# A change to a kernel

A Trainium2 kernel in Tile. Each change is traced through the code before it is run; then its result is given, and at the end why.

## The inputs

From the reference program:

~~~python
kernel_name = 'mk_vit_tower_d2_tok_img256_9cb0e7'
~~~

The reference program's inputs, by name, type and shape:

~~~text
x: float32 [4, 3, 224, 224]
L0_tok_ln1_g: float32 [192]
L0_tok_ln1_b: float32 [192]
L0_tok_W1: float32 [192, 256]
L0_tok_b1: float32 [256]
L0_tok_ln2_g: float32 [256]
L0_tok_ln2_b: float32 [256]
L0_tok_Wp1: float32 [256, 256]
L0_tok_bp1: float32 [256]
L0_tok_lnp_g: float32 [256]
L0_tok_lnp_b: float32 [256]
L0_tok_Wp2: float32 [256, 256]
L0_tok_bp2: float32 [256]
L0_attn_gamma: float32 [256]
L0_attn_beta: float32 [256]
L0_attn_Wq: float32 [256, 256]
L0_attn_Wk: float32 [256, 256]
L0_attn_Wv: float32 [256, 256]
L0_attn_Wg: float32 [256, 256]
L0_attn_bg: float32 [256]
L0_attn_Wo: float32 [256, 256]
L0_attn_bo: float32 [256]
L0_ffn_router_w1: float32 [256, 128]
L0_ffn_router_b1: float32 [128]
L0_ffn_router_w2: float32 [128, 6]
L0_ffn_router_b2: float32 [6]
L0_ffn_expert_w1: float32 [6, 256, 256]
L0_ffn_expert_b1: float32 [6, 256]
L0_ffn_expert_w2: float32 [6, 256, 256]
L0_ffn_expert_b2: float32 [6, 256]
L0_ffn_expert_w3: float32 [6, 256, 256]
L0_ffn_expert_b3: float32 [6, 256]
L1_attn_W_qkv: float32 [256, 768]
L1_attn_b_qkv: float32 [768]
L1_attn_W_out: float32 [256, 256]
L1_attn_b_out: float32 [256]
L1_ffn_sW1: float32 [256, 256]
L1_ffn_sb1: float32 [256]
L1_ffn_sW2: float32 [256, 128]
L1_ffn_sb2: float32 [128]
L1_ffn_sW3: float32 [128, 256]
L1_ffn_sb3: float32 [256]
L1_ffn_eW1: float32 [4, 256, 128]
L1_ffn_eb1: float32 [4, 128]
L1_ffn_eW2: float32 [4, 128, 64]
L1_ffn_eb2: float32 [4, 64]
L1_ffn_eW3: float32 [4, 64, 256]
L1_ffn_eb3: float32 [4, 256]
L1_ffn_gW: float32 [256, 4]
L1_ffn_gb: float32 [4]
~~~

## The kernel

This version passes the check below. Parts that the changes do not touch are left out, as marked.

~~~python
import math
from contextlib import ExitStack
import concourse.bass as bass
import concourse.tile as tile
from concourse import mybir
from concourse.masks import make_identity
from concourse._compat import with_exitstack
F32 = mybir.dt.float32
I32 = mybir.dt.int32
AF = mybir.ActivationFunctionType
ALU = mybir.AluOpType
AX = mybir.AxisListType
P = 128
TT = 112
NI = 4
TPI = 7
NT = NI * TPI
SEQ = TPI * TT
TOK = NI * SEQ
REP = 3
D = 256
# ... lines 22 to 26 left out
GT = 4
GN = GT * TT
HALF = SEQ // 2
E0 = 6
E1 = 4
BLK = 256
NBLK = (2 * TOK - E0) // BLK + E0
NEARLY = -(-(2 * 2 * SEQ - E0 * (BLK - 1)) // BLK)
QMAX = -(-TOK // BLK)
CAP = QMAX * BLK
DUMMY = E0 * CAP
XROWS = DUMMY + BLK
EW = 6 * D + 4
# ... lines 40 to 42 left out
def tile_vit_tower(ctx: ExitStack, tc: tile.TileContext, a: dict, out: bass.AP):
    nc = tc.nc
    const = ctx.enter_context(tc.tile_pool(name="const", bufs=1))
    res = ctx.enter_context(tc.tile_pool(name="res", bufs=1))
    small = ctx.enter_context(tc.tile_pool(name="small", bufs=3))
    layer0 = ctx.enter_context(ExitStack())
    wts = layer0.enter_context(tc.tile_pool(name="wts", bufs=1))
    psum = ctx.enter_context(tc.tile_pool(name="psum", bufs=7, space=bass.MemoryType.PSUM))
    psum_s = ctx.enter_context(tc.tile_pool(name="psum_s", bufs=1, space=bass.MemoryType.PSUM))
# ... lines 52 to 80 left out
    for n in (E0, E1):
# ... lines 82 to 86 left out
    before = const.tile([TT, TT], F32, tag="before", name="before")
# ... lines 88 to 91 left out
    base0 = const.tile([TT, E0], F32, tag="base0", name="base0")
    for e in range(E0):
        nc.vector.memset(base0[:, e : e + 1], float(CAP * e))
    NQ = QMAX * E0
    table = const.tile([1, 4, NQ], F32, tag="table", name="table")
    for q in range(QMAX):
        nc.vector.memset(table[:, 0, q * E0 : (q + 1) * E0], float(BLK * q))
    by_e = table.rearrange("r k (q e) -> r k q e", e=E0)
    for e in range(E0):
        for k, v in ((1, CAP * e - DUMMY), (2, EW * e), (3, D * e)):
# ... lines 102 to 114 left out
    rows = {}
    plan = []
    def want(key, src, n, width=P):
        rows[key] = sum(k for _, k, _ in plan)
# ... lines 119 to 127 left out
    want("eb1_0", a["L0_ffn_expert_b1"].rearrange("e (r p) -> (e r) p", p=P), 2 * E0)
    want("eb2_0", a["L0_ffn_expert_b2"].rearrange("e (r p) -> (e r) p", p=P), 2 * E0)
    want("eb1_1", a["L1_ffn_eb1"], E1)
    want("eb2_1", a["L1_ffn_eb2"].rearrange("(r i) k -> r (i k)", i=2), E1 // 2)
# ... lines 132 to 138 left out
    cols = const.tile([P, nrows], F32, tag="cols", name="cols")
    def col(key, i=0, n=P):
        return cols[:n, rows[key] + i : rows[key] + i + 1]
    def col2(key):
        return cols[:, rows[key] : rows[key] + 2]
    def spread(pool, key, src, eng=nc.gpsimd):
        n = src.shape[0]
        t = pool.tile([TT, n], F32, tag=key, name=key)
        eng.dma_start(out=t, in_=src.partition_broadcast(TT))
        return t
    def weight(pool, key, src, p=P, eng=nc.sync):
        k, n = src.shape
        t = pool.tile([p, k // p, n], F32, tag=key, name=key)
        eng.dma_start(out=t, in_=src.rearrange("(c p) n -> p c n", p=p))
        return t
    attention = ctx.enter_context(ExitStack())
    attw = attention.enter_context(tc.tile_pool(name="attw", bufs=1, side="right"))
    vT = attw.tile([P, 2, TOK], F32, tag="vT", name="vT")
    norm = [None]
    attr = attention.enter_context(tc.tile_pool(name="attr", bufs=2, side="right"))
    front = ctx.enter_context(ExitStack())
    tokw = front.enter_context(tc.tile_pool(name="tokw", bufs=2, side="right"))
    tok = ctx.enter_context(ExitStack())
    tokp = tok.enter_context(tc.tile_pool(name="tok", bufs=1))
# ... lines 163 to 165 left out
    for b in range(NI):
# ... lines 167 to 172 left out
    nc.scalar.dma_start(out=ln1[:1], in_=a["L0_tok_ln1_g"].unsqueeze(0))
    nc.scalar.dma_start(out=ln1[1:], in_=a["L0_tok_ln1_b"].unsqueeze(0))
# ... lines 175 to 177 left out
    dram = ctx.enter_context(tc.tile_pool(name="dram", bufs=1, space=bass.MemoryType.DRAM))
    xrows = dram.tile([XROWS, D], F32, tag="xrows", name="xrows")
    yrows = dram.tile([XROWS, D], F32, tag="yrows", name="yrows")
    b1 = spread(tokp, "b1", a["L0_tok_b1"])
# ... lines 182 to 189 left out
    Wk = weight(attw, "Wk", a["L0_attn_Wk"])
    Wv = weight(attw, "Wv", a["L0_attn_Wv"])
    bo = spread(attw, "bo", a["L0_attn_bo"])
    Wq = weight(attw, "Wq", a["L0_attn_Wq"])
    Wg = weight(attw, "Wg", a["L0_attn_Wg"])
    Wo = weight(attw, "Wo", a["L0_attn_Wo"])
    rw1 = weight(wts, "rw1", a["L0_ffn_router_w1"])
    rw2 = wts.tile([P, E0], F32, tag="rw2", name="rw2")
    nc.sync.dma_start(out=rw2, in_=a["L0_ffn_router_w2"])
    rb2 = spread(wts, "rb2", a["L0_ffn_router_b2"])
# ... lines 200 to 252 left out
    def mm_rows(tiles, xT, w, name, chunks=2):
        pm = ps_tile(name)[:TT].rearrange("p (t d) -> p t d", t=2)
        for i, t in enumerate(tiles):
# ... lines 256 to 260 left out
    def over(vec, n):
        return vec.unsqueeze(1).to_broadcast([TT, n, vec.shape[1]])
# ... lines 263 to 267 left out
    pT = tokp.tile([P, 2, NI * HP, HP], F32, tag="pT", name="pT")
    def turn_patches(k):
        for c in range(2):
# ... lines 271 to 278 left out
            nc.scalar.copy(
                pT[:, c, :, k * GT : (k + 1) * GT],
                pt[:, :GN].rearrange("p (w q) -> p q w", w=GT),
# ... lines 282 to 320 left out
    def patch_scales(st):
# ... lines 322 to 330 left out
        nc.vector.tensor_tensor(
            rr, v.unsqueeze(1).to_broadcast([TT, 4, HP]),
            mod4.unsqueeze(2).to_broadcast([TT, 4, HP]), ALU.mult,
# ... lines 334 to 344 left out
    with tc.manual_schedule(engines={mybir.EngineType.DVE, mybir.EngineType.PE}):
# ... lines 346 to 366 left out
        nc.vector.tensor_copy(cols, pc[:, :nrows])
    pTf = pT.rearrange("p c q w -> p c (q w)")
    def added(pm_of, dst, bias, stats, scale=None):
# ... lines 370 to 373 left out
        for two in halves(range(GT)):
# ... lines 375 to 379 left out
            else:
                for i, j in enumerate(two):
# ... lines 382 to 401 left out
    def turned_rows(xn, func, g, b):
        xT = tokw.tile([P, 2, GN], F32, tag=f"xT{g}", name=f"xT{g}")
# ... lines 404 to 439 left out
    def top2(lg, n, E, w):
        def b(x):
            return x.unsqueeze(2).to_broadcast([TT, n, E])
# ... lines 443 to 446 left out
        rk = rank[E][:TT].unsqueeze(1).to_broadcast([TT, n, E])
# ... lines 448 to 478 left out
    def centred_weights():
# ... lines 480 to 483 left out
        nc.vector.tensor_tensor(
            qkw, qkw, mean.unsqueeze(3).to_broadcast([P, 2, 2, D]), ALU.subtract
# ... lines 486 to 490 left out
        nc.vector.tensor_tensor(
            qkb, qkb, meanb.unsqueeze(2).to_broadcast([TT, 2, D]), ALU.subtract
# ... lines 493 to 524 left out
    keys = layer0.enter_context(tc.tile_pool(name="keys", bufs=1, reuse_waits="tile"))
# ... lines 526 to 528 left out
    att = ctx.enter_context(ExitStack())
    attm = att.enter_context(tc.tile_pool(name="attm", bufs=2, reuse_waits="tile"))
# ... lines 531 to 535 left out
    qTs, gates, atts, oTs, sums, rows0, turned0, logits0, picked, mixed = ({} for _ in range(10))
    pqs, pgs = {}, {}
    scatters = []
    def q_mm(s, o):
        if s >= NI:
# ... lines 541 to 548 left out
    def q_copy(s, o):
        if s >= NI:
# ... lines 551 to 553 left out
        for i, pq in enumerate(pqs.pop((s, o))):
            nc.scalar.copy(qTs[s][:, o, i * HALF : (i + 1) * HALF], pq)
    def gate_mm(s, o):
        pgs[s, o] = [
            mm_t(
                HALF, Wg, slice(o * P, (o + 1) * P),
                lambda c: mT[:, c, s * SEQ + i * HALF :][:, :HALF], "pg",
            )
            for i in range(2)
        ]
    def gate_act(s, o):
        gate = gates[s, o] = attr.tile([P, SEQ], F32, tag="gate", name="gate")
        for i, pg in enumerate(pgs.pop((s, o))):
            nc.scalar.activation(
                gate[:, i * HALF : (i + 1) * HALF], pg, AF.Tanh, bias=bgh[:, o : o + 1], scale=0.5
            )
    def products(s, o, ts=range(NI)):
        if s >= NI:
            return
        if s not in atts:
            atts[s] = small.tile([P, 2, NI], F32, tag="part", name="part")
# ... lines 575 to 580 left out
    def weights_of_images(s):
        pl = psum_s.tile([P, 512], F32, tag="pss", name="pl")
        nc.tensor.matmul(
            pl[:, : 2 * NI], headmask, atts[s].rearrange("p o t -> p (o t)"),
            start=True, stop=True,
        )
        plv = pl[:, : 2 * NI].rearrange("p (o t) -> p o t", t=NI)
        w = atts[s] = small.tile([P, 2, NI], F32, tag="att", name="att")
        mx = small.tile([P, 2], F32, tag="mx0", name="mx0")
        nc.vector.tensor_reduce(mx, plv, AX.X, ALU.max)
        nc.vector.tensor_tensor(w, plv, mx.unsqueeze(2).to_broadcast([P, 2, NI]), ALU.subtract)
        nc.scalar.activation(w, w, AF.Exp, scale=scale)
        nc.vector.tensor_reduce(mx, w, AX.X, ALU.add)
        nc.vector.reciprocal(mx, mx)
        nc.vector.scalar_tensor_tensor(
            w, w, 0.5, mx.unsqueeze(2).to_broadcast([P, 2, NI]), ALU.mult, ALU.mult
        )
# ... lines 598 to 605 left out
    def values(s, o, n0, n, ts=range(1, NI)):
        acc = oTs[s][:, o, n0 : n0 + n]
        for t in ts:
            nc.vector.scalar_tensor_tensor(
                acc, vT[:, o, t * SEQ + n0 : t * SEQ + n0 + n], atts[s][:, o, t : t + 1], acc,
                ALU.mult, ALU.add,
            )
        if NI - 1 in ts:
            nc.vector.scalar_tensor_tensor(
                acc, gates[s, o][:, n0 : n0 + n], 1.0, acc, ALU.add, ALU.mult
            )
    def attended(s, two):
        if s not in sums:
            sums[s] = [
                small.tile([TT, TPI], F32, tag=tag, name=tag) for tag in ("nm7", "ss7", "r7")
            ]
        nm, ss, r = sums[s]
        pm = mm_rows(two, lambda c, j: oTs[s][:, c, cut(j, 1)], Wo, "pwo")
        for i, j in enumerate(two):
            ht = h[:, s * TPI + j, :]
            nc.vector.scalar_tensor_tensor(
                ht, pm[:, i, :], 1.0, ht, ALU.mult, ALU.add, accum_out=nm[:, j : j + 1]
            )
        part = nm[:, two[0] : two[-1] + 1]
        nc.vector.tensor_scalar(part, part, -1.0 / D, None, ALU.mult)
        for j in two:
            nc.scalar.activation(
                junk, h[:, s * TPI + j, :], AF.Square, bias=nm[:, j : j + 1],
                accum_out=ss[:, j : j + 1],
            )
    def scales_of(u):
        b, j0, n = u
        nm, ss, r = (x[:, j0 : j0 + n] for x in sums[b])
        nc.scalar.activation(r, ss, AF.Sqrt, scale=1.0 / D, bias=eps[:TT])
    def shifts_of(u):
        b, j0, n = u
        nm, ss, r = (x[:, j0 : j0 + n] for x in sums[b])
        nc.vector.reciprocal(r, r)
        nc.vector.tensor_tensor(nm, nm, r, ALU.mult)
    def rows_of_part(u, both=False):
# ... lines 646 to 652 stand in the diff
            if both and j % 2:
                nc.vector.tensor_scalar(dst, src, v, m, ALU.mult, ALU.add)
            else:
                nc.scalar.activation(dst, src, AF.Identity, scale=v, bias=m)
    def pieces(u):
        b, j0, n = u
        return [(k, min(GT, n - k)) for k in range(0, n, GT)]
    def turn_part(u, both=False):
        b, j0, n = u
        def put(c, pt):
            dst = xT[:, c, cut(k, m)]
            if both and c:
                nc.vector.tensor_copy(dst, pt)
            else:
                nc.scalar.copy(dst, pt)
        xT = turned0[u] = route.tile([P, 2, SEQ], F32, tag="xT0", name="xT0")
        for k, m in pieces(u):
            transposed(rows0[b][:, j0 + k : j0 + k + m], m, put)
    def router(u):
        xT = turned0[u]
        rT = turned0[u] = route.tile([P, SEQ], F32, tag="rT0", name="rT0")
        for k, m in pieces(u):
            nc.scalar.activation(
                rT[:, cut(k, m)],
                mm_t(m * TT, rw1, slice(0, P), lambda c: xT[:, c, cut(k, m)], "pr"),
                AF.Relu, bias=col("router_b1"),
            )
    def router_logits(u):
        b, j0, n = u
        rT = turned0.pop(u)
        pr = psum_s.tile([P, 512], F32, tag="pss", name="plg")
        for j in range(n):
            nc.tensor.matmul(
                pr[:TT, j * E0 : (j + 1) * E0], rT[:, cut(j, 1)], rw2, start=True, stop=True
            )
        logits0[u] = pr[:TT, : n * E0].rearrange("p (j e) -> p j e", e=E0)
    running = [None]
    def choose(u):
        b, j0, n = u
        def t7(tag, *shape):
            return small.tile([TT, *shape], F32, tag=tag, name=tag)
        def wide(x):
            return x.unsqueeze(2).to_broadcast([TT, n, E0])
        rk = rank[E0][:TT].unsqueeze(1).to_broadcast([TT, n, E0])
        lg = t7("lg7", n, E0)
        nc.vector.tensor_tensor(lg, logits0.pop(u), over(rb2, n), ALU.add)
        m = t7("m7", n)
        nc.vector.tensor_reduce(m, lg, AX.X, ALU.max)
        nc.vector.tensor_tensor(lg, lg, wide(m), ALU.subtract)
        sel = t7("sel7", 2, n, E0)
        nc.vector.scalar_tensor_tensor(sel[:, 0], lg, 0.0, rk, ALU.is_equal, ALU.mult)
        nc.vector.tensor_reduce(m, sel[:, 0], AX.X, ALU.max)
        nc.vector.tensor_tensor(sel[:, 0], sel[:, 0], wide(m), ALU.is_equal)
        left = t7("left7", n, E0)
        nc.vector.scalar_tensor_tensor(left, sel[:, 0], -1e30, lg, ALU.mult, ALU.add)
        second = t7("second7", n)
        nc.vector.tensor_reduce(second, left, AX.X, ALU.max)
        nc.vector.tensor_tensor(sel[:, 1], left, wide(second), ALU.is_equal)
        nc.vector.tensor_tensor(sel[:, 1], sel[:, 1], rk, ALU.mult)
        nc.vector.tensor_reduce(m, sel[:, 1], AX.X, ALU.max)
        nc.vector.tensor_tensor(sel[:, 1], sel[:, 1], wide(m), ALU.is_equal)
        tiles = t7("tiles7", n + 1, E0)
        if running[0] is None:
            nc.vector.memset(tiles[:, 0, :], 0.0)
        else:
            nc.vector.tensor_copy(tiles[:, 0, :], running[0])
        nc.vector.tensor_tensor(tiles[:, 1:, :], sel[:, 0], sel[:, 1], ALU.add)
        if n == 7:
            odd = tiles.rearrange("p (k i) e -> p k i e", i=2)
            nc.vector.tensor_tensor(odd[:, :, 1], odd[:, :, 1], odd[:, :, 0], ALU.add)
            for k in (0, 4):
                nc.vector.tensor_tensor(
                    tiles[:, k + 2 : k + 4], tiles[:, k + 2 : k + 4], over(tiles[:, k + 1], 2),
                    ALU.add,
                )
            nc.vector.tensor_tensor(tiles[:, 4:], tiles[:, 4:], over(tiles[:, 3], 4), ALU.add)
        else:
            for j in range(n):
                nc.vector.tensor_tensor(tiles[:, j + 1], tiles[:, j + 1], tiles[:, j], ALU.add)
        running[0] = tiles[:, n, :]
        picked[u] = sel, tiles
        mixed[u] = lg, second
    def count(u):
        b, j0, n = u
        sel, tiles = picked[u]
        pc = psum_s.tile([P, 512], F32, tag="pss", name="pcount")
        out_ = pc[:TT, : n * E0]
        for k in range(2):
            nc.tensor.matmul(
                out_, before, sel[:, k].rearrange("p j e -> p (j e)"), start=(k == 0), stop=False
            )
        nc.tensor.matmul(
            out_, allones, tiles[:, :n, :].rearrange("p j e -> p (j e)"), start=False, stop=True
        )
        picked[u] = sel, out_.rearrange("p (j e) -> p j e", e=E0)
    def send(u):
        b, j0, n = u
        t0 = b * TPI + j0
        sel, before_ = picked.pop(u)
        at = small.tile([TT, n, E0], F32, tag="at7", name="at7")
        nc.vector.tensor_tensor(at, before_, over(base0, n), ALU.add)
        nc.vector.tensor_tensor(
            sel, sel, at.unsqueeze(1).to_broadcast([TT, 2, n, E0]), ALU.mult
        )
        place = small.tile([TT, 2, n], F32, tag="place7", name="place7")
        nc.vector.tensor_reduce(place, sel, AX.X, ALU.add)
        nc.vector.tensor_copy(pos[:, :, t0 : t0 + n], place)
        for j in range(n):
            for k in range(2):
                put = nc.gpsimd.indirect_dma_start(
                    out=xrows[:, :],
                    out_offset=bass.IndirectOffsetOnAxis(
                        ap=pos[:, k, t0 + j : t0 + j + 1], axis=0
                    ),
                    in_=rows0[b][:, j0 + j, :], in_offset=None,
                )
                tc.declare_no_dep(put.ins, group="scatter", reason="distinct rows")
                tc.add_to_no_dep_group("scatter", put.ins)
                if b >= 2:
                    tc.declare_no_dep(put.ins, group="early block", reason="distinct rows")
                    tc.add_to_no_dep_group("late scatter", put.ins)
                scatters.append(put.ins.name)
    def rows_in_all():
        often = small.tile([TT, QMAX, E0], F32, tag="often", name="often", bufs=1)
        nc.vector.tensor_copy(often, running[0].unsqueeze(1).to_broadcast([TT, QMAX, E0]))
# ... lines 778 to 812 left out
    def later_blocks():
        pn = rows_in_all()
        used = small.tile([NQ, 1], F32, tag="used", name="used", bufs=1)
        nc.vector.tensor_tensor(used, pn, tcol[:, 0:1], ALU.is_gt)
        nc.vector.tensor_tensor(used, used, taken, ALU.subtract)
        metas[1] = meta_of(used, numbered(used), NBLK - NEARLY)
# ... lines 819 to 822 left out
    def mix2(u):
        b, j0, n = u
        lg, second = mixed[u]
        z = small.tile([TT, n], F32, tag="z7", name="z7")
        nc.vector.tensor_reduce(z, lg, AX.X, ALU.add)
        nc.vector.reciprocal(z, z)
        nc.vector.scalar_tensor_tensor(second, second, 1.0, z, ALU.subtract, ALU.mult)
        nc.scalar.activation(second, second, AF.Exp)
    def mix3(u):
        b, j0, n = u
        t0 = b * TPI + j0
        lg, second = mixed.pop(u)
        first = wk[:, 0, t0 : t0 + n]
        z = small.tile([TT, n], F32, tag="z7", name="z7")
        nc.vector.tensor_scalar(z, second, 1.0, None, ALU.add)
        nc.vector.reciprocal(first, z)
        nc.vector.tensor_tensor(wk[:, 1, t0 : t0 + n], second, first, ALU.mult)
# ... lines 840 to 852 left out
    def keys_values(g):
        t0 = groups[g][0]
        at = cut(t0, GT)
# ... lines 856 to 862 left out
        for w, dst in ((Wk, kT), (Wv, vT)):
            for o in range(2):
                nc.scalar.copy(
                    dst[:, o, at],
                    mm_t(GN, w, slice(o * P, (o + 1) * P), lambda c: mT[:, c, at], "pkv"),
                )
            if dst is kT and g + 1 < len(groups):
                second_rows(g + 1, stats)
        ht = h[:, t0 : t0 + GT, :]
        nc.vector.tensor_tensor(ht, ht, over(bo, GT), ALU.add)
    with tc.manual_schedule(engines=by_hand):
        second_rows(0, second_norm(0))
        tokenize(len(groups))
        keys_values(0)
        tokenize(len(groups) + 1)
        for g in range(1, len(groups)):
            keys_values(g)
            if g == 1:
                for o in range(2):
                    q_mm(0, o)
                    q_copy(0, o)
            t, rest = divmod((g + 1) * GT, TPI)
            if rest < GT and g + 1 < len(groups):
                for o in range(2):
                    products(0, o, [t - 1])
    front.close()
    route = attention.enter_context(
        tc.tile_pool(name="route", bufs=1, side="right", reuse_waits="tile")
    )
    junk = route.tile([TT, D], F32, tag="junk", name="junk")
    with tc.manual_schedule(engines=by_hand):
        for s in range(NI - 1):
            u = (s - 1, 0, TPI) if s else None
            past = (s - 2, 0, TPI) if s >= 2 else None
# ... lines 897 to 902 stand in the diff
                    products(0, o, [NI - 1])
            else:
                products(s, 1, range(2))
            if u:
# ... lines 907 to 923 stand in the diff
            if past:
                mix2(past)
            if u:
                choose(u)
                count(u)
            q_mm(s + 1, 1)
            q_copy(s + 1, 1)
            values(s, 1, 0, SEQ, range(1, 3))
            if u:
                send(u)
            if past:
                mix3(past)
            values(s, 1, 0, SEQ, range(3, NI))
            products(s + 1, 0, range(2))
            for k, two in enumerate(halves(range(TPI))):
                attended(s, two)
                if k < 2:
                    products(s + 1, 0, [2 + k])
            if s == 2:
                early_blocks()
    ewf, work, scattered = [None], [None], len(scatters)
    own, rowof, inT, hid2, h1s = ({} for _ in range(5))
    def meta(k, i):
        return metas[0][0:1, k, i : i + 1] if i < NEARLY else (
            metas[1][0:1, k, i - NEARLY : i - NEARLY + 1]
        )
    def load(i):
        if i >= NBLK:
            return
        row = rowof[i] = nc.sync.value_load(meta(0, i), min_val=0, max_val=DUMMY)
        x = inT[i] = work[0].tile([P, 2, D], F32, tag="xb", name="xb", bufs=4)
        get = nc.sync.dma_start(
            out=x, in_=xrows[bass.ds(row, BLK), :].rearrange("(t p) d -> p t d", p=P)
        )
        if i < NEARLY:
            tc.declare_no_dep(get.ins, group="late scatter", reason="distinct rows")
            tc.add_to_no_dep_group("early block", get.ins)
        for name in scatters[: scattered if i < NEARLY else None]:
            tc.add_manual_dep(
                get.ins, name,
                mybir.DependencyInfo(
                    mybir.DependencyClass.Sync, mybir.DependencyReason.DATA
                ),
                reason="rows scattered",
            )
    def own_weights(i):
# ... lines 970 to 976 stand in the diff
            return
        x = inT.pop(i)
        pt = ps_tile("ptb").rearrange("p (c n) -> p c n", c=2)
        for c in range(2):
            for t in range(2):
                nc.tensor.transpose(
                    pt[:, c, t * P : (t + 1) * P], x[:, t, c * P : (c + 1) * P], ident
                )
        xT = inT[i] = work[0].tile([P, 2, BLK], F32, tag="xTb", name="xTb")
        nc.scalar.copy(xT, pt)
    def hidden(i, k):
        w = own[i]
        src = inT.pop(i) if k == 0 else h1s.pop(i)
        wm = w[:, k * 2 * D : (k + 1) * 2 * D].rearrange("p (c n) -> p c n", c=2)
        dst = work[0].tile([P, 2, BLK], F32, tag=f"hb{k}", name=f"hb{k}")
        for o in range(2):
            pm = ps_tile("pb")[:, :BLK]
            for c in range(2):
                nc.tensor.matmul(
                    pm, wm[:, c, o * P : (o + 1) * P], src[:, c, :],
                    start=(c == 0), stop=(c == 1),
                )
            b = w[:, 6 * D + 2 * k + o : 6 * D + 2 * k + o + 1]
            if o == 0 or i < NEARLY:
                nc.scalar.activation(dst[:, o, :], pm, AF.Relu, bias=b)
            else:
                nc.vector.tensor_scalar(dst[:, o, :], pm, b, 0.0, ALU.add, ALU.max)
        (hid2 if k else h1s)[i] = dst
    def rows_back(i):
        src, w = hid2.pop(i), own.pop(i)
        wm = w[:, 4 * D : 6 * D].rearrange("p (c n) -> p c n", c=2)
        pm = ps_tile("pyb").rearrange("p (t d) -> p t d", t=2)
        for t in range(2):
            for c in range(2):
                nc.tensor.matmul(
                    pm[:, t, :], src[:, c, t * P : (t + 1) * P], wm[:, c, :],
                    start=(c == 0), stop=(c == 1),
                )
        off = nc.vector.value_load(meta(2, i), min_val=0, max_val=(E0 - 1) * D)
        y = work[0].tile([P, 2, D], F32, tag="yb", name="yb")
        nc.vector.tensor_tensor(
            y, pm, eb3[:, bass.ds(off, D)].unsqueeze(1).to_broadcast([P, 2, D]), ALU.add
        )
        put = nc.sync.dma_start(
            out=yrows[bass.ds(rowof.pop(i), BLK), :].rearrange("(t p) d -> p t d", p=P), in_=y
        )
        tc.declare_no_dep(put.ins, group="fetched", reason="other rows")
    s = NI - 1
    past, u, ua, ub = (s - 2, 0, TPI), (s - 1, 0, TPI), (s, 0, GT), (s, GT, TPI - GT)
    rest = (GN, SEQ - GN)
    with tc.manual_schedule(engines=by_hand):
        scales_of(u)
        gate_mm(s, 0)
        gate_mm(s, 1)
# ... lines 1031 to 1145 stand in the diff
            mix3(v)
    assert NEARLY == 7
    attention.close()
    w1p = ctx.enter_context(tc.tile_pool(name="w1p", bufs=1, side="right", reuse_waits="tile"))
    Wqkv = weight(w1p, "Wqkv", a["L1_attn_W_qkv"])
# ... lines 1151 to 1177 stand in the diff
    lina = linear.enter_context(
        tc.tile_pool(name="lina", bufs=2, side="right", reuse_waits="tile")
    )
    xas = [lina.tile([TT, GT, XW], F32, tag=f"xa{i}", name=f"xa{i}", bufs=1) for i in range(4)]
    for xa in xas:
        nc.gpsimd.memset(xa[:, :, D : D + 2], 1.0)
    xTs, qTs, uks, qks, sums, gs, kvos, stats, ys = ({} for _ in range(9))
    def fetch(u):
        if u >= len(units):
            return
        b, j0, n = units[u]
        y = ys[u] = lina.tile([TT, GT, 2, D], F32, tag="ys", name="ys", bufs=3)
        for j in range(n):
            for k in range(2):
                t = b * TPI + j0 + j
                got = nc.gpsimd.indirect_dma_start(
                    out=y[:, j, k, :], out_offset=None, in_=yrows[:, :],
                    in_offset=bass.IndirectOffsetOnAxis(ap=pos[:, k, t : t + 1], axis=0),
                )
                tc.add_to_no_dep_group("fetched", got.ins)
    def stats_one(u, j):
        if u >= len(units) or j >= units[u][2]:
            return
        b, j0, n = units[u]
        t = b * TPI + j0 + j
        for k in range(2):
            nc.vector.scalar_tensor_tensor(
                h[:, t, :], ys[u][:, j, k, :], wk[:, k, t : t + 1], h[:, t, :],
                ALU.mult, ALU.add,
            )
        if j == 0:
# ... lines 1209 to 1212 left out
        nc.vector.bn_stats(st[:, j, :], h[:, b * TPI + j0 + j, :])
        nc.vector.bn_aggr(mv[:, j, :], st[:, j, :])
    def normalise(u):
# ... lines 1216 to 1218 left out
        t0 = b * TPI + j0
# ... lines 1220 to 1232 left out
    def x_t(u):
        n = units[u][2]
        xT = xTs[u] = lina.tile([P, 2, GN], F32, tag="lxT", name="lxT", bufs=4)
        transposed(xas[u % 4], n, lambda c, pt: copy_out(xT[:, c, : n * TT], pt))
    after = {}
    for u, (b, j0, n) in enumerate(units[:3]):
        last = (b * TPI + j0 + n) * TT
        most = {2: 8, 4: 18}.get(-(-last // BLK), NBLK)
        after[u] = min(NBLK, NEARLY + most) - 1
    assert after[0] < after[1] < after[2] == NBLK - 1
    with tc.manual_schedule(engines={mybir.EngineType.DVE, mybir.EngineType.SP}):
        own_weights(NEARLY)
        turned(NEARLY)
        for i in range(NEARLY, NBLK + 1):
            if i < NBLK:
                load(i + 3)
                hidden(i, 0)
            rows_back(i - 1)
            own_weights(i + 1)
            turned(i + 1)
            if i < NBLK:
                hidden(i, 1)
            if i == NEARLY + 1:
                centred_weights()
            if i == NEARLY + 3:
                Wvo, bvo, bres = layer1_weights()
            for u in range(3):
                if i - 1 == after[u]:
                    fetch(u)
            for u, wait in ((0, 4), (1, 2)):
                j = i - 1 - after[u] - wait
                if 0 <= j < units[u][2]:
                    stats_one(u, j)
                elif j == units[u][2]:
                    normalise(u)
# ... lines 1268 to 1273 stand in the diff
    for w in ws:
        nc.vector.memset(w, 0.0)
        nc.vector.memset(w[:, :, E1 : E1 + 1], 1.0)
    xns, xT1s, wTs, wbs = {}, {}, {}, {}
    def rows_in(g):
        if g < len(groups):
            xns[g] = normalised(lambda j: h[:, g * GT + j, :], GT)
    def turn_rows(g):
        if g < len(groups):
            xT = xT1s[g] = early.tile([P, 2, GN], F32, tag="xT1", name="xT1")
            transposed(xns.pop(g), GT, lambda c, pt: copy_out(xT[:, c, :], pt))
    def gate(g):
        if g >= len(groups):
            return
        xT = xT1s[g]
        pg = psum_s.tile([P, 512], F32, tag="pss", name="pgate")[:, :TT]
        for c in range(2):
            for j in range(GT):
                nc.tensor.matmul(
                    pg[32 * j : 32 * (j + 1), :], gW[:, c, :], xT[:, c, cut(j, 1)],
                    start=(c == 0), stop=(c == 1),
                )
        gT = early.tile([P, TT], F32, tag="gT", name="gT", bufs=1)
        nc.scalar.copy(gT, pg)
        pt = psum_s.tile([P, 512], F32, tag="pss", name="pgT1")[:TT, :P]
        nc.tensor.transpose(pt, gT, ident)
        lg = small.tile([TT, GT, E1], F32, tag="lg1", name="lg1")
        nc.vector.tensor_tensor(
            lg, pt.rearrange("p (j e) -> p j e", e=32)[:, :, :E1], over(gb, GT), ALU.add
        )
        top2(lg, GT, E1, ws[g % 2][:, :, :E1])
    def weights_out(g):
# ... lines 1306 to 1313 left out
        wb = wbs[g] = late[0].tile([P, E1 // 2, GN], F32, tag="wb", name="wb")
        by_e = wd.rearrange("(j q) t -> q j t", q=32)
        for r in range(E1 // 2):
# ... lines 1317 to 1321 left out
    def shared1(g):
        s1 = early.tile([P, 2, GN], F32, tag="hid0", name="s1")
        for o in range(2):
            pm = mm_t(GN, sW1, slice(o * P, (o + 1) * P), lambda c: xT1s[g][:, c, :], "ps1")
# ... lines 1326 to 1328 left out
    lin = linear.enter_context(tc.tile_pool(name="lin", bufs=2, reuse_waits="tile"))
# ... lines 1330 to 1382 left out
    def q_t(u):
        n = units[u][2]
        qT = qTs[u] = lin.tile([P, 2, GN], F32, tag="lqT", name="lqT", bufs=3)
        transposed(qks.pop(u), n, lambda c, pt: copy_out(qT[:, c, : n * TT], pt))
    def k_x(b):
# ... lines 1388 to 1399 left out
        for c in range(2):
            pg = ps_tile("pukx")[:, : D + 2]
            for j in range(TPI):
                u, k = (2 * b, j) if j < GT else (2 * b + 1, j - GT)
                nc.tensor.matmul(
                    pg, uks[u][:, k, c * P : (c + 1) * P], xas[u % 4][:, k, : D + 2],
                    start=(j == 0), stop=(j == TPI - 1),
# ... lines 1407 to 1434 left out
    def rows_out(u):
        b, j0, n = units[u]
        xT, qT, kvo = xTs.pop(u), qTs.pop(u), kvos[b]
        for two in halves(range(n)):
            pm = ps_tile("pout")[:TT].rearrange("p (t d) -> p t d", t=2)
            for i, j in enumerate(two):
# ... lines 1441 to 1450 left out
            t = b * TPI + j0 + two[0]
# ... lines 1452 to 1454 left out
    for u in range(len(units) + 3):
# ... lines 1456 to 1483 left out
        if u >= 2 and u % 2 == 0 and u // 2 <= NI:
            k_x(u // 2 - 1)
    linear.close()
    with tc.tile_pool(name="ffn1", bufs=2) as work:
        late[0] = work
        s1 = shared1(0)
        weights_out(0)
        for g, tiles in enumerate(groups):
# ... lines 1492 to 1497 left out
            def first(e1, r):
                for i in range(2):
                    pm = mm_t(GN, eW1[2 * r + i], slice(0, P), lambda c: xT[:, c, :], "pe1")
                    bias_relu(e1[:, i, :], pm, col("eb1_1", 2 * r + i))
            def second(e1, r):
                p2 = ps_tile("pe2")
                for i in range(2):
                    nc.tensor.matmul(
                        p2[64 * i : 64 * (i + 1), :GN], eW2[:, 2 * r + i, :], e1[:, i, :],
                        start=True, stop=True,
                    )
                e2 = work.tile([P, GN], F32, tag=f"e2_{r}", name="e2")
                nc.scalar.activation(e2, p2[:, :GN], AF.Relu, bias=col("eb2_1", r))
                nc.vector.tensor_tensor(e2, wbs[g][:, r, :], e2, ALU.mult)
                return e2
            e1 = [work.tile([P, 2, GN], F32, tag=f"hid1_{r}", name="e1", bufs=1) for r in range(2)]
            first(e1[0], 0)
            gate(g + 1)
            s2 = work.tile([P, GN], F32, tag="rT", name="s2")
            bias_relu(s2, mm_t(GN, sW2, slice(0, P), lambda c: s1[:, c, :], "ps2"), col("sb2"))
# ... lines 1518 to 1521 left out
            for j in range(GT):
                k = slice(32 * j, 32 * j + E1 + 1)
                nc.tensor.matmul(pms[j], wT[k], lastb[k], start=True, stop=False)
            for j in range(GT):
                nc.tensor.matmul(pms[j], s2[:, cut(j, 1)], sW3[:, 0, :], start=False, stop=False)
            pairs.append(second(e1[1], 1))
            steps = [(r, j) for r in range(E1 // 2) for j in range(GT)]
            if g == len(groups) - 1:
                steps.sort(key=lambda x: x[1])
            for r, j in steps:
                nc.tensor.matmul(
                    pms[j], pairs[r][:, cut(j, 1)], eW3[:, r, :], start=False, stop=(r == 1)
                )
            weights_out(g + 1)
            for j, t in enumerate(tiles):
                nc.vector.tensor_tensor(h[:, t, :], pms[j], h[:, t, :], ALU.add)
                b, i = divmod(t, TPI)
# ... lines 1539 to 1541 left out
_INS = [
# ... lines 1543 to 1548 left out
    "L1_attn_W_qkv", "L1_attn_b_qkv", "L1_attn_W_out", "L1_attn_b_out", "L1_ffn_sW1", "L1_ffn_sb1",
    "L1_ffn_sW2", "L1_ffn_sb2", "L1_ffn_sW3", "L1_ffn_sb3", "L1_ffn_eW1", "L1_ffn_eb1",
    "L1_ffn_eW2", "L1_ffn_eb2", "L1_ffn_eW3", "L1_ffn_eb3", "L1_ffn_gW", "L1_ffn_gb",
]
def kernel(**inputs):
# ... lines 1554 to 1564 left out
    out = nc.dram_tensor("out_0_dram", (NI, REP * SEQ, D), F32, kind="ExternalOutput").ap()
# ... lines 1566 to 1569 left out
~~~

## The check

Each version is built for the chip and then run in the instruction-level simulator with its race detector on. The run must end, and the outputs must be finite and agree with the reference within bounds. A version can fail by a data race, a semaphore race, a deadlock, NaN or inf, wrong values, a read of memory that it has not written, or a refusal by the build. The simulator fills memory that was never written with NaN and refuses most reads of bytes that still belong to an earlier tile. Tile gives a tile its slot at its first write; tiles of one tag take their slots in the order in which the code first writes them, while other ready work may be reordered; a deadlock over slots is found when the kernel is built.

## Change 1, to the kernel above

~~~diff
--- before.py
+++ after.py
@@ -646,7 +646,7 @@
         b, j0, n = u
         nm, ss, r = sums[b]
         if j0 == 0:
-            rows0[b] = route.tile([TT, TPI, D], F32, tag="xn0", name="xn0", bufs=3)
+            rows0[b] = route.tile([TT, TPI, D], F32, tag="xn0", name="xn0", bufs=2)
         for j in range(j0, j0 + n):
             dst, src = rows0[b][:, j, :], h[:, b * TPI + j, :]
             m, v = nm[:, j : j + 1], r[:, j : j + 1]
@@ -897,6 +897,7 @@
             if u:
                 scales_of(u)
             gate_mm(s, 0)
+            gate_mm(s, 1)
             gate_act(s, 0)
             if s == 0:
                 for o in range(2):
@@ -907,17 +908,17 @@
                 shifts_of(u)
                 rows_of_part(u)
                 products(s, 1, range(2, NI))
+            weights_of_images(s)
+            if u:
                 turn_part(u)
-            weights_of_images(s)
             first_value(s, 0, 0, SEQ, nc.vector)
             first_value(s, 1, 0, SEQ, nc.scalar)
+            gate_act(s, 1)
             if past:
                 mix1(past)
             if u:
                 router(u)
                 router_logits(u)
-            gate_mm(s, 1)
-            gate_act(s, 1)
             values(s, 0, 0, SEQ)
             q_mm(s + 1, 0)
             q_copy(s + 1, 0)
@@ -970,7 +971,7 @@
         if i >= NBLK:
             return
         off = nc.vector.value_load(meta(1, i), min_val=0, max_val=(E0 - 1) * EW)
-        w = own[i] = work[0].tile([P, EW], F32, tag="own", name="own")
+        w = own[i] = work[0].tile([P, EW], F32, tag="own", name="own", bufs=3)
         nc.vector.tensor_copy(w, ewf[0][:, bass.ds(off, EW)])
     def turned(i):
         if i >= NBLK:
@@ -1031,115 +1032,114 @@
         gate_act(s, 0)
         products(s, 1, range(2))
         shifts_of(u)
-        rows_of_part(u)
+        gate_act(s, 1)
         products(s, 1, range(2, NI))
-        turn_part(u)
-        gate_act(s, 1)
+        weights_of_images(s)
     att.close()
     work[0] = layer0.enter_context(tc.tile_pool(name="blocks", bufs=2, reuse_waits="tile"))
     ew = keys.tile([P, E0, EW], F32, tag="kq", name="ew")
     ewf[0] = ew.rearrange("p e n -> p (e n)")
-    for e in range(E0):
-        for i, name in enumerate(("expert_w1", "expert_w2", "expert_w3")):
-            nc.sync.dma_start(
-                out=ew[:, e, i * 2 * D : (i + 1) * 2 * D].rearrange("p (c n) -> p c n", c=2),
-                in_=a[f"L0_ffn_{name}"][e].rearrange("(c p) n -> p c n", p=P),
-            )
     eb3 = work[0].tile([P, E0 * D], F32, tag="eb3", name="eb3", bufs=1)
     nc.gpsimd.dma_start(
         out=eb3, in_=a["L0_ffn_expert_b3"].rearrange("e n -> (e n)").partition_broadcast(P)
     )
     with tc.manual_schedule(engines=by_hand | {ENG.SP}):
-        for i in range(4):
+        for i in range(3):
             load(i)
-        weights_of_images(s)
+        for e in range(E0):
+            for i, name in enumerate(("expert_w1", "expert_w2", "expert_w3")):
+                nc.sync.dma_start(
+                    out=ew[:, e, i * 2 * D : (i + 1) * 2 * D].rearrange("p (c n) -> p c n", c=2),
+                    in_=a[f"L0_ffn_{name}"][e].rearrange("(c p) n -> p c n", p=P),
+                )
+        load(3)
         first_value(s, 0, 0, GN, nc.vector)
         first_value(s, 1, 0, GN, nc.scalar)
+        rows_of_part(u)
         mix1(past)
-        router(u)
-        router_logits(u)
         values(s, 0, 0, GN)
-        mix2(past)
-        choose(u)
-        count(u)
-        values(s, 1, 0, GN, range(1, 3))
-        send(u)
-        mix3(past)
+        values(s, 1, 0, GN)
+        turn_part(u)
         for o in range(2):
             first_value(s, o, *rest, nc.scalar)
-        values(s, 1, 0, GN, range(3, NI))
-        for i in (0, 1):
-            b = cols[:, rows[f"eb{i + 1}_0"] :][:, : 2 * E0].rearrange("p (e r) -> p e r", r=2)
-            nc.vector.tensor_copy(ew[:, :, 6 * D + 2 * i : 6 * D + 2 * i + 2], b)
-        turned(0)
         values(s, 0, *rest, range(1, 3))
         attended(s, [0, 1])
         values(s, 0, *rest, range(3, NI))
         attended(s, [2, 3])
+        values(s, 1, *rest)
+        router(u)
+        scales_of(ua)
+        router_logits(u)
+        attended(s, [4, 5])
+        shifts_of(ua)
+        rows_of_part(ua)
+        attended(s, [6])
+        for i in (0, 1):
+            b = cols[:, rows[f"eb{i + 1}_0"] :][:, : 2 * E0].rearrange("p (e r) -> p e r", r=2)
+            nc.vector.tensor_copy(ew[:, :, 6 * D + 2 * i : 6 * D + 2 * i + 2], b)
+        choose(u)
+        turned(0)
+        turn_part(ua)
         own_weights(0)
-        scales_of(ua)
+        scales_of(ub)
+        count(u)
         hidden(0, 0)
-        values(s, 1, *rest, range(1, 3))
+        shifts_of(ub)
+        rows_of_part(ub, both=True)
         own_weights(1)
         turned(1)
+        router(ua)
+        send(u)
         hidden(0, 1)
-        shifts_of(ua)
-        rows_of_part(ua)
-        values(s, 1, *rest, range(3, NI))
+        turn_part(ub, both=True)
+        router_logits(ua)
+        own_weights(2)
         hidden(1, 0)
         rows_back(0)
         load(4)
-        turn_part(ua)
-        attended(s, [4, 5])
-        attended(s, [6])
-        router(ua)
-        scales_of(ub)
-        own_weights(2)
+        mix2(past)
+        choose(ua)
+        router(ub)
         turned(2)
         hidden(1, 1)
-        shifts_of(ub)
-        rows_of_part(ub, both=True)
-        router_logits(ua)
-        turn_part(ub, both=True)
-        choose(ua)
+        count(ua)
         hidden(2, 0)
+        send(ua)
         rows_back(1)
         load(5)
-        count(ua)
-        router(ub)
+        router_logits(ub)
         own_weights(3)
         turned(3)
         hidden(2, 1)
-        send(ua)
-        router_logits(ub)
+        choose(ub)
         hidden(3, 0)
         rows_back(2)
         load(6)
-        choose(ub)
         own_weights(4)
+        count(ub)
         turned(4)
         hidden(3, 1)
-        count(ub)
+        send(ub)
         hidden(4, 0)
         rows_back(3)
-        send(ub)
         own_weights(5)
+        mix3(past)
         turned(5)
+        later_blocks()
         hidden(4, 1)
-        later_blocks()
         hidden(5, 0)
         rows_back(4)
+        load(7)
+        load(8)
         own_weights(6)
         turned(6)
-        load(7)
-        load(8)
         hidden(5, 1)
         hidden(6, 0)
         rows_back(5)
         load(9)
-        hidden(6, 1)
         for v in (u, ua, ub):
             mix1(v)
+        hidden(6, 1)
         for v in (u, ua, ub):
             mix2(v)
         for v in (u, ua, ub):
@@ -1151,27 +1151,6 @@
     Wout = weight(w1p, "Wout", a["L1_attn_W_out"])
     bqkv = spread(w1p, "bqkv", a["L1_attn_b_qkv"], nc.sync)
     bout = spread(w1p, "bout", a["L1_attn_b_out"], nc.sync)
-    fw1 = ctx.enter_context(
-        tc.tile_pool(name="ffn1w", bufs=1, side="right", reuse_waits="tile")
-    )
-    sW1 = weight(fw1, "sW1", a["L1_ffn_sW1"])
-    sW2 = weight(fw1, "sW2", a["L1_ffn_sW2"])
-    sW3 = weight(fw1, "sW3", a["L1_ffn_sW3"])
-    eW1 = [weight(fw1, f"eW1_{e}", a["L1_ffn_eW1"][e]) for e in range(E1)]
-    eW2 = fw1.tile([P, E1, 64], F32, tag="eW2", name="eW2")
-    nc.sync.dma_start(out=eW2, in_=a["L1_ffn_eW2"].rearrange("e k n -> k e n"))
-    eW3 = fw1.tile([P, E1 // 2, D], F32, tag="eW3", name="eW3")
-    nc.sync.dma_start(out=eW3, in_=a["L1_ffn_eW3"].rearrange("(r i) k n -> (i k) r n", i=2))
-    gW = fw1.tile([P, 2, 32], F32, tag="gW", name="gW")
-    nc.vector.memset(gW, 0.0)
-    nc.sync.dma_start(out=gW[:, :, :E1], in_=a["L1_ffn_gW"].rearrange("(c p) n -> p c n", p=P))
-    gb = spread(fw1, "gb", a["L1_ffn_gb"])
-    lastb = fw1.tile([P, D], F32, tag="lastb", name="lastb")
-    for j in range(GT):
-        nc.gpsimd.dma_start(out=lastb[32 * j : 32 * j + E1], in_=a["L1_ffn_eb3"])
-        nc.gpsimd.dma_start(
-            out=lastb[32 * j + E1 : 32 * j + E1 + 1], in_=a["L1_ffn_sb3"].unsqueeze(0)
-        )
     units = [(b, j0, n) for b in range(NI) for j0, n in ((0, 4), (4, 3))]
     XW = D + 8
     linear = ctx.enter_context(ExitStack())
@@ -1268,6 +1247,25 @@
             if i - 1 == after[0] + 10:
                 x_t(0)
     layer0.close()
+    fw1 = ctx.enter_context(tc.tile_pool(name="ffn1w", bufs=1, reuse_waits="tile"))
+    sW1 = weight(fw1, "sW1", a["L1_ffn_sW1"])
+    sW2 = weight(fw1, "sW2", a["L1_ffn_sW2"])
+    sW3 = weight(fw1, "sW3", a["L1_ffn_sW3"])
+    eW1 = [weight(fw1, f"eW1_{e}", a["L1_ffn_eW1"][e]) for e in range(E1)]
+    eW2 = fw1.tile([P, E1, 64], F32, tag="eW2", name="eW2")
+    nc.sync.dma_start(out=eW2, in_=a["L1_ffn_eW2"].rearrange("e k n -> k e n"))
+    eW3 = fw1.tile([P, E1 // 2, D], F32, tag="eW3", name="eW3")
+    nc.sync.dma_start(out=eW3, in_=a["L1_ffn_eW3"].rearrange("(r i) k n -> (i k) r n", i=2))
+    gW = fw1.tile([P, 2, 32], F32, tag="gW", name="gW")
+    nc.vector.memset(gW, 0.0)
+    nc.sync.dma_start(out=gW[:, :, :E1], in_=a["L1_ffn_gW"].rearrange("(c p) n -> p c n", p=P))
+    gb = spread(fw1, "gb", a["L1_ffn_gb"], nc.sync)
+    lastb = fw1.tile([P, D], F32, tag="lastb", name="lastb")
+    for j in range(GT):
+        nc.sync.dma_start(out=lastb[32 * j : 32 * j + E1], in_=a["L1_ffn_eb3"])
+        nc.sync.dma_start(
+            out=lastb[32 * j + E1 : 32 * j + E1 + 1], in_=a["L1_ffn_sb3"].unsqueeze(0)
+        )
     early = ctx.enter_context(tc.tile_pool(name="ffn1a", bufs=2, reuse_waits="tile"))
     norm[0] = early
     ws = [early.tile([TT, GT, 32], F32, tag=f"ws{i}", name=f"ws{i}", bufs=1) for i in range(2)]
~~~

### Trace

1. The diff, hunk by hunk.
- `xn0` (pool `route`): bufs 3 to 2.
- Loop over s = 0..2: `gate_mm(s, 1)` moves up beside `gate_mm(s, 0)`; `weights_of_images(s)` moves ahead of `turn_part(u)`; `gate_act(s, 1)` moves ahead of `mix1(past)`. This touches the PSUM tiles, tag `pss` and tag `gate`.
- `own` (pool `blocks`): bufs 2 to 3, one more tile of 6160 bytes per partition (1540 fp32).
- Last section: `weights_of_images(s)` moves before `att.close()`; `rows_of_part(u)` and `turn_part(u)` move later; the expert weight DMAs are issued after three loads; `router`, `choose`, `count` and `send` are laid out anew for u, ua and ub, and `mix2`/`mix3` for past. Tags: `xn0`, `xT0`, `rT0`, `pss`, `sel7`, `tiles7`, `lg7`, `second7`, `own`, `xb`.
- The `ffn1w` pool moves after `layer0.close()`, off the right side, with `gb` and `lastb` loaded from SP.

2. Does `xn0` with two slots suffice? Its tiles are rows0[0] (s=1), rows0[1] (s=2), rows0[2] (`rows_of_part(u)`) and rows0[3] (`rows_of_part(ua)`). The third needs rows0[0], last read by the scatters of `send` at s=1. The fourth needs rows0[1], last read by the scatters at s=2. Neither waits on a later call. rows0[2] is read by `send(u)`, after `rows_of_part(ua)`, but it sits in the other slot. `rows_of_part(ub)` has j0=4 and makes no new tile. This closes.

3. PSUM in the loop. The two `gate_mm` calls hold four `pg` tiles. `gate_act(s, 0)` frees two, and `turn_part(u)` then needs four in sequence (pieces of 4 and 3 tiles, two chunks each), each freed by its own ACT copy. With bufs=7, two waiting `pg` tiles leave five. The bodies of `ps_tile` and `transposed` are left out, but if all share one rotation, the eighth tile falls on the first `pg`, read by `gate_act(s, 0)` earlier on ACT. No cycle appears.

4. Tag `gate`, bufs=2: `gate_act(s, 1)` takes the slot of an earlier gate. Order (s-1,0), (s-1,1), (s,0), (s,1): it needs (s-1,1), whose last read is `values(s - 1, 1, 0, SEQ, range(3, NI))`, in the earlier trip. Closed.

5. Tag `pss` has one slot, so a new tile that comes between `router_logits` and `choose`, or between `count` and `send`, has to wait for the held tile's reader. In the new order: `weights_of_images(s)`; `router_logits(u)`, `choose(u)`; `count(u)`, `send(u)`; `router_logits(ua)`, `choose(ua)`; `count(ua)`, `send(ua)`; `router_logits(ub)`, `choose(ub)`; `count(ub)`, `send(ub)`; then `later_blocks()`. Each holder's printed reader precedes the next writer.

6. Tags `xT0` and `rT0`, one slot each. `turn_part(ua)` follows `router(u)`; `turn_part(ub)` follows `router(ua)`; `router(ua)` follows `router_logits(u)`; `router(ub)` follows `router_logits(ua)`. Closed.

7. Block buffers. `own_weights(2)` comes before `rows_back(0)`, so own[0], own[1] and own[2] are live together. The old two slots would not hold them; three do. `own_weights(3)` comes after `rows_back(1)`. `xb` has four: `load(4)` follows `turned(0)`, `load(7)` and `load(8)` follow `turned(3)` and `turned(4)`, `load(9)` follows `turned(5)`. `metas[1]` is set by `later_blocks()` before `load(7)`. Closed.

8. The `small` pool has bufs=3, and `t7` passes no bufs. `sel7` and `tiles7`: each `sel` is popped by `send`, and the running count is copied by the next `choose`. `lg7` and `second7` live longer: `mixed[u] = lg, second` keeps them until `mix3`, which does `lg, second = mixed.pop(u)` and reads `second` in `nc.vector.tensor_scalar(z, second, 1.0, None, ALU.add)`.

9. Numbering `second7` by call of `choose`:
- #1: image 0, s=1. `mix3(past)` at s=2 ends it.
- #2: image 1, s=2. It is `past` in the last section.
- #3: `choose(u)`, image 2.
- #4: `choose(ua)`. Takes #1's slot, which is free.
- #5: `choose(ub)`. #3 and #4 wait for the `mix3` loop at the end of the section, so the only slot it can take is #2's.
When is #2 released?

10. Before the change, `mix3(past)` stood after `send(u)`, ahead of `choose(ua)`, so #2 was free by #5. Now the order is `mix2(past)`, `choose(ua)`, `send(ua)`, `router_logits(ub)`, `choose(ub)`, `own_weights(4)`, `count(ub)`, `send(ub)`, `rows_back(3)`, `own_weights(5)`, `mix3(past)`. The first write of #5 is `nc.vector.tensor_reduce(second, left, AX.X, ALU.max)` on VectorE. It must wait for #2's last readers, which are `mix3(past)`'s `tensor_scalar` and `nc.vector.tensor_tensor(wk[:, 1, t0 : t0 + n], second, first, ALU.mult)`, both on VectorE and later in the code.

11. Can something loosen it? The section runs under `tc.manual_schedule(engines=by_hand | {ENG.SP})`. The definition of `by_hand` is left out; the hand interleaving of VectorE steps with the others fits only with DVE in it. With DVE in `by_hand`, `tc.manual_schedule` keeps VectorE's instructions in the order written, so a later `mix3` cannot overtake. Could `mix1(past)` swap `second` for another tile? Its body is left out; `mix2` rereads `mixed[u]` and works on `second` in place, and `mix3` reads the pair from the same entry, so nothing printed suggests a swap.

12. `lg7` for comparison: #2's `lg` is last read in `mix2(past)` (`tensor_reduce(z, lg, ...)`), before `choose(ua)`. #5 of `lg7` can therefore be placed. Only `second7` closes the cycle, with four values live (past, u, ua, ub) in three slots.

13. Remaining places. `ew` is written after `products` of image 3 have been issued, so the reuse of `kq` waits only on earlier work. The bias columns of `ew` are copied before `own_weights(0)`. `scales_of(ua)` follows `attended(s, [2, 3])`, and `scales_of(ub)` follows `attended(s, [6])`. `fw1` is created before its first printed use in `gate`. Its DMA operands are plain fp32 copies, legal on SP. The space total cannot be formed from the printed lines.

14. Weighing: the only fault found is the slot cycle on `second7`. VectorE would have to run `mix3(past)` before `choose(ub)`, yet the code fixes the opposite order. It does not depend on timing, and a slot deadlock is found at the build, ahead of any simulated value. The forecast is a deadlock; the left-out `by_hand` and `mix1` are the remaining doubt.

Verdict before the run: it deadlocks (chance of passing: 6 in 100).

### Result

The version deadlocked.

~~~text
DeadlockException: Deadlock detected!
Tile second7_3009 (needed by I-3010, InstTensorReduce from kernel.py::709) is waiting for a slot of tag 'second7' (without tag= or offset=, a tile's tag is its name) of pool 'small' (bufs=3); all of that tag's slots are held by second7_2246, second7_2639, second7_2862.
If the tiles on a line above must be live at the same time, raise bufs= for their tag or give some of them another tag.
  line 1564, in kernel: with tile.TileContext(nc) as tc:
~~~

## Trying a fix

Step 10 found it. `second7_3009`, wanted by I-3010, is the tile of `choose(ub)`; `second7_2246`, `second7_2639` and `second7_2862`, in order of number, are those of past, u and ua. `mix3(past)` must again precede `choose(ub)`, which needs no fourth slot.

~~~diff
--- before.py
+++ after.py
@@ -1112,4 +1112,5 @@
         turned(3)
         hidden(2, 1)
+        mix3(past)
         choose(ub)
         hidden(3, 0)
@@ -1124,5 +1125,4 @@
         rows_back(3)
         own_weights(5)
-        mix3(past)
         turned(5)
         later_blocks()
~~~

With `mix3(past)` ahead of `choose(ub)`, at most three `second7` tiles are live: u, ua and ub. `mix3(past)` needs only the Exp of `mix2(past)`, issued earlier, and its `z7` tile is short-lived. No bytes are added. The doubt left is what the first deadlock may have hidden: the third `own` slot, the moved `ffn1w` pool and left-out bodies. A pass is likelier than not. Chance of passing: 77 in 100.

The patched version passed the check.

The build and the simulated check pass, though nothing ran on a chip. The patch cures the fault and gives up only the late place of `mix3(past)`; a fourth `second7` slot was not tested. The try's "must again precede" is too strong: the message also offers "raise bufs= for their tag or give some of them another tag", so the order is needed only while all these tiles share three slots. The pass covers the moved `ffn1w` pool and the third `own` slot as they stand in this version; it does not show that the third slot is needed.

## Why change 1 failed

The rule comes from the message: when all of a tag's slots are held, a new tile of that tag waits until one of those slots is released. If no other slot of the tag can come free, a release that stands behind the waiting write on the same hand-ordered engine never comes.

The kernel before the change had `mix3(past)` right after `send(u)`, before `choose(ua)`. That left at most three values of `second7` live.

On a chip. The build stops while the instructions are being ordered, so no program exists and nothing reaches a chip.

The trace in hindsight. The forecast was right. Steps 9 and 10 decided it, and the message confirms the tag, the pool, the bufs and three holders.

Step 11 rested on the left-out `by_hand` and `mix1` body; the result fits what it assumed of each. Step 3 rested on the left-out `ps_tile` and `transposed`, and step 13 formed no space total. The patched version keeps those parts of the change and passes the check. Step 12's finding that `lg7` can be placed agrees with the message naming only `second7`, and with the pass. Step 7 counts three `own` tiles in the new order, but that count alone does not show that two slots would deadlock: in the printed lines the write of `own_weights(2)` on VectorE could wait for the matmuls of `rows_back(0)` on TensorE, which need no later VectorE step.

To carry over. When a hand schedule moves the last reader of a rotating tile later, or a new first write earlier, count the tiles of that tag alive at each new first write against bufs, including values carried over from an earlier loop. Where the count exceeds bufs, the write has to wait for a release. That is a deadlock only if the release itself must wait for the write, for example by standing behind it on the same hand-ordered engine or through a chain of waits over other engines.
